# A change to a kernel

A Trainium2 kernel in raw Bass. Each change is traced through the code before it is run; then its result is given, and at the end why.

## The inputs

The reference program's inputs, by name, type and shape:

~~~text
x: float32 [2, 2048, 640]
ctx_2048: float32 [2, 77, 1024]
fside_Bx4x4_0: float32 [2, 4, 4]
L0_xattn_w_q: float32 [640, 640]
L0_xattn_w_k: float32 [1024, 640]
L0_xattn_w_v: float32 [1024, 640]
L0_xattn_w_k_ip: float32 [1024, 640]
L0_xattn_w_v_ip: float32 [1024, 640]
L0_xattn_w_out: float32 [640, 640]
L0_xattn_b_out: float32 [640]
~~~

## The kernel

This version passes the check below.

~~~python
from contextlib import ExitStack
import concourse.bass as bass
from concourse import mybir
F32 = mybir.dt.float32
F32R = mybir.dt.float32r
ALU = mybir.AluOpType
ACT = mybir.ActivationFunctionType
AX_X = mybir.AxisListType.X
P = 128
BATCH, SEQ, D, C = 2, 2048, 640, 1024
HEADS, DH = 20, 32
DUMMY, IP = 4, 4
TOKENS = 77
TEXT = TOKENS - DUMMY - IP
IMG = DUMMY + IP
IMG_PAD = 32
CTX_COLS = 2 * TEXT + IMG_PAD
BOXES = 4
GRID_W, GRID_H = 64, 32
NEG = -10000.0
SCALE = float(DH) ** -0.5
KD = D // P
KC = C // P
HG = P // DH
GW = HG * TOKENS
W = 512
QT = W // P
TILES = SEQ // W
UNITS = BATCH * TILES * KD
PER_TURN = BATCH * KD
AHEAD_Q, AHEAD_S = 2, 1
LATE = KD - 2
BEHIND_OUT = KD
def xattn_kernel(nc, x, ctx, bbox, grid, eye, w_q, w_k, w_v, w_k_ip, w_v_ip, w_out, b_out, out):
    es = ExitStack()
    at = {}
    top = [-(-nc.sbuf_base // 32) * 32]
    def sb(name, shape, dt=F32):
        at[name] = top[0]
        n = 4
        for s in shape[1:]:
            n *= s
        top[0] += -(-n // 32) * 32
        assert top[0] <= nc.sbuf_usable_end, (name, top[0], nc.sbuf_usable_end)
        return nc.alloc_sbuf_tensor_at(name, shape, dt, offset=at[name])
    def over(name, owner, shape, offset=0):
        return nc.alloc_sbuf_tensor_at(name, shape, F32, offset=at[owner] + offset)
    def sem(name):
        return es.enter_context(nc.semaphore(name))
    with es:
        stage = sb("stage", [P, KD, D])
        x_hi = sb("x_hi", [P, BATCH, KD, W], F32R)
        x_lo = sb("x_lo", [P, BATCH, KD, W], F32R)
        wq_hi = sb("wq_hi", [P, KD, D], F32R)
        wq_lo = sb("wq_lo", [P, KD, D], F32R)
        wo_hi = sb("wo_hi", [P, KD, D], F32R)
        wo_lo = sb("wo_lo", [P, KD, D], F32R)
        k_hi = sb("k_hi", [P, BATCH, KD, GW], F32R)
        k_lo = sb("k_lo", [P, BATCH, KD, GW], F32R)
        v = sb("v", [P, BATCH, D])
        q_hi = sb("q_hi", [P, 2, W], F32R)
        q_lo = sb("q_lo", [P, 2, W], F32R)
        prob = sb("prob", [P, 2, QT, GW])
        prob_t = sb("prob_t", [P, HG, W])
        o_hi = sb("o_hi", [P, BATCH, KD, W], F32R)
        o_lo = sb("o_lo", [P, BATCH, KD, W], F32R)
        res = sb("res", [P, 2, W])
        eye_sb = sb("eye_sb", [P, P + BATCH * IMG])
        ident = eye_sb[:, 0:P]
        fold = eye_sb[:, P:P + BATCH * IMG]
        mask = sb("mask", [P, BATCH, TILES, QT, IMG])
        bias = sb("bias", [P, KD])
        box = sb("box", [P, BATCH, BOXES, 4])
        grid_sb = sb("grid_sb", [P, 1 + TILES * QT])
        text_max = sb("text_max", [P, 2, QT, HG])
        img_max = sb("img_max", [P, 2, QT, HG])
        den = sb("den", [P, 2, 2, QT * HG])
        rden = sb("rden", [P, 2, 2, QT * HG])
        half, second = [P, KC // 2, D], KD * W * 4
        wk_raw = over("wk_raw0", "x_hi", half, second), over("wk_raw1", "x_lo", half, second)
        wki_raw = over("wki_raw0", "wo_hi", half), over("wki_raw1", "wo_lo", half)
        wv_raw = over("wv_raw0", "o_hi", half), over("wv_raw1", "o_lo", half)
        wvi_raw = over("wvi_raw0", "o_hi", half, second), over("wvi_raw1", "o_lo", half, second)
        ctx_sb = over("ctx_sb", "prob_t", [P, KC, CTX_COLS])
        img_part = over("img_part", "prob_t", [P, D], KC * CTX_COLS * 4)
        vt = over("vt", "prob", [P, KD, BATCH, TOKENS], QT * GW * 4)
        assert KC * CTX_COLS + D <= HG * W and KD * BATCH * TOKENS <= QT * GW
        ps = es.enter_context(nc.psum_tensor("ps", [P, 8, 512], F32))
        Q_BANK, OUT_BANK, T_BANK, O_BANK = 4, 5, 6, 7
        stage_loaded = [sem(f"stage_loaded{k}") for k in range(KD)]
        stage_hi = sem("stage_hi")
        stage_lo = sem("stage_lo")
        small_loaded = sem("small_loaded")
        ctx_loaded = sem("ctx_loaded")
        raw_loaded = {n: [sem(f"{n}_loaded{h}") for h in range(2)] for n in ("wk", "wki", "wv", "wvi")}
        zeroed = sem("zeroed")
        part_made = sem("part_made")
        part_copied = sem("part_copied")
        pad_zeroed = sem("pad_zeroed")
        mask_step = sem("mask_step")
        kt_made = sem("kt_made")
        k_hi_done = sem("k_hi_done")
        k_lo_done = sem("k_lo_done")
        vt_made = sem("vt_made")
        vt_copied = sem("vt_copied")
        v_made = sem("v_made")
        v_copied = sem("v_copied")
        q_made = sem("q_made")
        q_hi_done = sem("q_hi_done")
        q_lo_done = sem("q_lo_done")
        scores_made = sem("scores_made")
        scores_used = sem("scores_used")
        text_max_done = sem("text_max_done")
        img_max_done = sem("img_max_done")
        shifted = sem("shifted")
        exp_done = sem("exp_done")
        sums_done = sem("sums_done")
        rden_done = sem("rden_done")
        prob_done = sem("prob_done")
        t_made = sem("t_made")
        t_copied = sem("t_copied")
        o_made = sem("o_made")
        o_hi_done = sem("o_hi_done")
        o_lo_done = sem("o_lo_done")
        out_made = sem("out_made")
        res_loaded = [sem(f"res_loaded{k}") for k in range(2)]
        late_loaded = [sem(f"late_loaded{k}") for k in range(LATE)]
        finished = sem("finished")
        stored = [sem(f"stored{k}") for k in range(2)]
        def num(i, c, each=1, plus=0):
            return i * (each * PER_TURN) + (each * c + plus)
        def place(i, c):
            return (c // KD) % BATCH, i + c // PER_TURN, c % KD
        def turns(eng, prologue, step, epilogue):
            prologue()
            for c in range(KD):
                step(0, c)
            with eng.Fori(0, (UNITS - PER_TURN) // PER_TURN) as i:
                for c in range(KD, KD + PER_TURN):
                    step(i, c)
            for c in range(UNITS - KD, UNITS):
                step(0, c)
            epilogue()
        def exists(i, c):
            return not isinstance(i, int) or 0 <= c < UNITS
        def is_late(i, c):
            return isinstance(i, int) and c >= UNITS - LATE
        def out_tile(i, c):
            if is_late(i, c):
                k = c - (UNITS - LATE)
                return stage[:, k, 0:W], late_loaded[k], 16
            return res[:, c % 2, :], res_loaded[c % 2], i * (16 * PER_TURN // 2) + 16 * (c // 2 + 1)
        G_WQ, G_X0, G_X1, G_WO = range(4)
        def x_group(c):
            return c // KD + 2 if c // KD >= 2 else G_X0 + c // KD
        def stage_jobs(i, c):
            at = c % KD
            if at < 3:
                return [("x", c - at + KD + k) for k in (2 * at, 2 * at + 1) if k < KD and exists(i, c - at + KD)]
            if isinstance(i, int) and c < KD:
                return [("w_out", k) for k in ((0, 1, 2) if at == 3 else (3, 4))]
            return []
        def load_raw(eng, name, pair, src):
            for h in range(2):
                eng.dma_start(pair[h][:, :, :],
                              src[4 * h:4 * h + 4].rearrange("k p n -> p k n")).then_inc(raw_loaded[name][h], 16)
        block = es.enter_context(nc.Block())
        @block.sync
        def _(sp):
            def load(group, kt, dst_w, src, turn=0):
                job = group * KD + kt
                if group >= 1:
                    sp.wait_ge(stage_lo, turn + job - KD + 1)
                sp.dma_start(stage[:, kt, 0:dst_w], src).then_inc(stage_loaded[kt], 16)
            def residual(i, c):
                tile, loaded, _ = out_tile(i, c)
                if (not isinstance(i, int) or c >= 2) and not is_late(i, c):
                    sp.wait_ge(stored[c % 2], i * (16 * PER_TURN // 2) + 16 * (c // 2))
                sp.dma_start(tile, x[num(i, c)]).then_inc(loaded, 16)
            def store(i, c):
                sp.wait_ge(finished, num(i, c, 1, 1))
                sp.dma_start(out[num(i, c)], out_tile(i, c)[0]).then_inc(stored[c % 2], 16)
            def prologue():
                sp.dma_start(ctx_sb[:, :, :], ctx).then_inc(ctx_loaded, 16)
                load_raw(sp, "wk", wk_raw, w_k)
                load_raw(sp, "wki", wki_raw, w_k_ip)
                sp.dma_start(box[:, :, :, :], bbox).then_inc(small_loaded, 16)
                sp.dma_start(grid_sb[:, :], grid).then_inc(small_loaded, 16)
                sp.dma_start(bias[:, :], b_out).then_inc(small_loaded, 16)
                sp.dma_start(eye_sb[:, :], eye).then_inc(small_loaded, 16)
                for kt in range(KD):
                    load(G_WQ, kt, D, w_q[kt])
                for kt in range(KD):
                    load(G_X0, kt, W, x[kt])
            def step(i, c):
                for what, k in stage_jobs(i, c):
                    if what == "x":
                        load(x_group(k), k % KD, W, x[num(i, k)], turn=i * PER_TURN)
                    else:
                        load(G_WO, k, D, w_out[k])
                if exists(i, c - BEHIND_OUT + 1):
                    residual(i, c - BEHIND_OUT + 1)
                if exists(i, c - BEHIND_OUT):
                    store(i, c - BEHIND_OUT)
            def epilogue():
                for c in range(UNITS - KD + 1, UNITS):
                    residual(0, c)
                for c in range(UNITS - KD, UNITS):
                    store(0, c)
                for k in range(2):
                    sp.wait_ge(stored[k], 16 * (UNITS // 2))
            turns(sp, prologue, step, epilogue)
        @block.gpsimd
        def _(pool):
            def low(group, kt, turn, width, raw_chunk, hi, lo):
                job = group * KD + kt
                pool.wait_ge(stage_hi, turn + job + 1)
                nc.gpsimd.tensor_tensor(lo, raw_chunk, hi.bitcast(F32), ALU.subtract).then_inc(stage_lo, 1)
            def x_low(i, c):
                b, _, kt = place(i, c)
                low(x_group(c), kt, i * PER_TURN, W, stage[:, kt, 0:W], x_hi[:, b, kt, :], x_lo[:, b, kt, :])
            def prologue():
                for kt in range(KD):
                    low(G_WQ, kt, 0, D, stage[:, kt, :], wq_hi[:, kt, :], wq_lo[:, kt, :])
                for kt in range(KD):
                    x_low(0, kt)
            def step(i, c):
                par = c % 2
                pool.wait_ge(rden_done, num(i, c, 1, 1))
                e = prob[:, par, :, :].rearrange("p q (h k) -> p (q h) k", k=TOKENS)
                nc.gpsimd.tensor_tensor(e[:, :, 0:TEXT], e[:, :, 0:TEXT],
                                        rden[:, par, 0, :].unsqueeze(2).to_broadcast([P, QT * HG, TEXT]), ALU.mult)
                nc.gpsimd.tensor_tensor(e[:, :, TEXT:TOKENS], e[:, :, TEXT:TOKENS],
                                        rden[:, par, 1, :].unsqueeze(2).to_broadcast([P, QT * HG, IMG]),
                                        ALU.mult).then_inc(prob_done, 1)
                for what, k in stage_jobs(i, c):
                    if what == "x":
                        x_low(i, k)
                    else:
                        low(G_WO, k, 0, D, stage[:, k, :], wo_hi[:, k, :], wo_lo[:, k, :])
            turns(pool, prologue, step, lambda: None)
        @block.scalar
        def _(act):
            def high(group, kt, turn, i16, raw_chunk, hi):
                act.wait_ge(stage_loaded[kt], i16 + 16 * (group + 1))
                nc.scalar.activation(hi, raw_chunk, ACT.Copy).then_inc(stage_hi, 1)
            def x_high(i, c):
                b, _, kt = place(i, c)
                if not isinstance(i, int) or c >= 2 * KD:
                    act.wait_ge(q_made, num(i, (c // KD - 1) * KD))
                high(x_group(c), kt, i * PER_TURN, i * (16 * BATCH), stage[:, kt, 0:W], x_hi[:, b, kt, :])
            def q_high(i, c):
                act.wait_ge(q_made, num(i, c, 1, 1))
                if not isinstance(i, int) or c >= 2:
                    act.wait_ge(scores_made, num(i, c - 2, 2, 2))
                nc.scalar.activation(q_hi[:, c % 2, :], ps[:, Q_BANK, :], ACT.Copy, scale=SCALE).then_inc(q_hi_done, 1)
            def exp(i, c):
                act.wait_ge(shifted, num(i, c, 1, 1))
                nc.scalar.activation(prob[:, c % 2, :, :], prob[:, c % 2, :, :], ACT.Exp).then_inc(exp_done, 1)
            def prologue():
                copy_part(0)
                act.wait_ge(zeroed, 1)
                for g in range(KD):
                    act.wait_ge(kt_made, g + 1)
                    for j in range(HG):
                        rows = slice(DH * j, DH * j + DH)
                        last = nc.scalar.activation(
                            k_hi[rows, :, g, TOKENS * j:TOKENS * j + TOKENS],
                            ps[rows, g, 0:BATCH * TOKENS].rearrange("p (b n) -> p b n", b=BATCH), ACT.Copy)
                    last.then_inc(k_hi_done, 1)
                for kt in range(KD):
                    high(G_WQ, kt, 0, 0, stage[:, kt, :], wq_hi[:, kt, :])
                load_raw(act, "wv", wv_raw, w_v)
                load_raw(act, "wvi", wvi_raw, w_v_ip)
                for kt in range(KD):
                    x_high(0, kt)
                q_high(0, 0)
                q_high(0, 1)
                exp(0, 0)
                copy_part(1)
                for g in range(KD):
                    act.wait_ge(vt_made, g + 1)
                    nc.scalar.activation(vt[:, g, :, :],
                                         ps[:, g, 0:BATCH * TOKENS].rearrange("p (b n) -> p b n", b=BATCH),
                                         ACT.Copy).then_inc(vt_copied, 1)
                act.wait_ge(v_made, 1)
                for b in range(BATCH):
                    nc.scalar.activation(v[0:TOKENS, b, 0:512], ps[0:TOKENS, OUT_BANK + b, :], ACT.Copy)
                nc.scalar.activation(v[0:TOKENS, :, 512:D],
                                     ps[0:TOKENS, OUT_BANK + 2, 0:BATCH * P].rearrange("p (b n) -> p b n", b=BATCH),
                                     ACT.Copy).then_inc(v_copied, 1)
            def copy_part(n):
                act.wait_ge(part_made, n + 1)
                nc.scalar.activation(img_part[:, 0:512], ps[:, T_BANK, :], ACT.Copy)
                nc.scalar.activation(img_part[:, 512:D], ps[:, O_BANK, 0:D - 512], ACT.Copy).then_inc(part_copied, 1)
            def step(i, c):
                b, t, g = place(i, c)
                if exists(i, c + AHEAD_Q):
                    q_high(i, c + AHEAD_Q)
                for j in range(HG):
                    act.wait_ge(t_made, num(i, c, HG, j + 1))
                    if j == 0:
                        if isinstance(i, int) and c == 0:
                            act.wait_ge(pad_zeroed, 1)
                        else:
                            act.wait_ge(o_made, num(i, c))
                    nc.scalar.activation(prob_t[0:TOKENS, j, :], ps[0:TOKENS, T_BANK + j % 2, :], ACT.Copy).then_inc(t_copied, 1)
                    if j == 0 and exists(i, c + AHEAD_S):
                        exp(i, c + AHEAD_S)
                for what, k in stage_jobs(i, c):
                    if what == "x":
                        x_high(i, k)
                    else:
                        high(G_WO, k, 0, 0, stage[:, k, :], wo_hi[:, k, :])
                act.wait_ge(o_made, num(i, c, 1, 1))
                if not isinstance(i, int) or c >= 2 * KD:
                    act.wait_ge(out_made, num(i, (c // KD - 1) * KD))
                nc.scalar.activation(o_hi[:, b, g, :], ps[:, O_BANK, :], ACT.Copy).then_inc(o_hi_done, 1)
            turns(act, prologue, step, lambda: None)
        @block.vector
        def _(dve):
            def q_low(i, c):
                dve.wait_ge(q_hi_done, num(i, c, 1, 1))
                nc.vector.scalar_tensor_tensor(out=q_lo[:, c % 2, :], in0=ps[:, Q_BANK, :], scalar=SCALE,
                                               in1=q_hi[:, c % 2, :].bitcast(F32), op0=ALU.mult,
                                               op1=ALU.subtract).then_inc(q_lo_done, 1)
            def shift_pair(i, c, p):
                b, t, g = place(i, c)
                par, qs = c % 2, slice(2 * p, 2 * p + 2)
                s = ps[:, qs, 0:GW].rearrange("p q (h k) -> p q h k", k=TOKENS)
                e = prob[:, par, qs, :].rearrange("p q (h k) -> p q h k", k=TOKENS)
                dve.wait_ge(scores_made, num(i, c, 2, p + 1))
                nc.vector.tensor_reduce(text_max[:, par, qs, :], s[:, :, :, 0:TEXT], AX_X, ALU.max).then_inc(text_max_done, 1)
                if p == 0 and (not isinstance(i, int) or c >= 2):
                    dve.wait_ge(t_made, num(i, c - 2, HG, HG))
                nc.vector.tensor_tensor(e[:, :, :, TEXT:TOKENS], s[:, :, :, TEXT:TOKENS],
                                        mask[:, b, t, qs, :].unsqueeze(2).to_broadcast([P, 2, HG, IMG]), ALU.add)
                dve.wait_ge(text_max_done, num(i, c, 2, p + 1))
                nc.vector.tensor_tensor(e[:, :, :, 0:TEXT], s[:, :, :, 0:TEXT],
                                        text_max[:, par, qs, :].unsqueeze(3).to_broadcast([P, 2, HG, TEXT]),
                                        ALU.subtract).then_inc(scores_used, 1)
            def shift_img(i, c):
                par = c % 2
                e = prob[:, par, :, :].rearrange("p q (h k) -> p (q h) k", k=TOKENS)[:, :, TEXT:TOKENS]
                m = img_max[:, par, :, :].rearrange("p q h -> p (q h)")
                dve.wait_ge(scores_used, num(i, c, 2, 2))
                nc.vector.tensor_reduce(m, e, AX_X, ALU.max).then_inc(img_max_done, 1)
                dve.wait_ge(img_max_done, num(i, c, 1, 1))
                nc.vector.tensor_tensor(e, e, m.unsqueeze(2).to_broadcast([P, QT * HG, IMG]),
                                        ALU.subtract).then_inc(shifted, 1)
            def sums(i, c):
                par = c % 2
                e = prob[:, par, :, :].rearrange("p q (h k) -> p (q h) k", k=TOKENS)
                dve.wait_ge(exp_done, num(i, c, 1, 1))
                nc.vector.tensor_reduce(den[:, par, 0, :], e[:, :, 0:TEXT], AX_X, ALU.add)
                nc.vector.tensor_reduce(den[:, par, 1, :], e[:, :, TEXT:TOKENS], AX_X, ALU.add).then_inc(sums_done, 1)
                dve.wait_ge(sums_done, num(i, c, 1, 1))
                if not isinstance(i, int) or c >= 2:
                    dve.wait_ge(prob_done, num(i, c - 2, 1, 1))
                nc.vector.reciprocal(rden[:, par, :, :], den[:, par, :, :]).then_inc(rden_done, 1)
            def finish(i, c, bank=OUT_BANK):
                tile, loaded, n = out_tile(i, c)
                dve.wait_ge(out_made, num(i, c, 1, 1))
                dve.wait_ge(loaded, n)
                nc.vector.scalar_tensor_tensor(out=tile, in0=ps[:, bank, :],
                                               scalar=bias[:, c % KD:c % KD + 1], in1=tile,
                                               op0=ALU.add, op1=ALU.add).then_inc(finished, 1)
            def masks():
                steps = [0]
                def then(ins):
                    steps[0] += 1
                    ins.then_inc(mask_step, 1)
                    dve.wait_ge(mask_step, steps[0])
                blocks = [P, TILES * QT, BOXES]
                gx = grid_sb[:, 0:1].unsqueeze(2).to_broadcast(blocks)
                gy = grid_sb[:, 1:].unsqueeze(2).to_broadcast(blocks)
                inside = prob[:, 0, 0, 0:BATCH * TILES * QT * BOXES].rearrange("p (b t m) -> p b t m", b=BATCH, m=BOXES)
                test = prob[:, 0, 1, 0:BATCH * TILES * QT * BOXES].rearrange("p (b t m) -> p b t m", b=BATCH, m=BOXES)
                any_in = prob[:, 0, 2, 0:BATCH * TILES * QT].rearrange("p (b t) -> p b t", b=BATCH)
                dve.wait_ge(small_loaded, 64)
                for b in range(BATCH):
                    edge = [box[:, b, :, k].unsqueeze(1).to_broadcast(blocks) for k in range(4)]
                    then(nc.vector.tensor_tensor(inside[:, b], gx, edge[0], ALU.is_ge))
                    for coord, side, op in ((gx, 2, ALU.is_le), (gy, 1, ALU.is_ge), (gy, 3, ALU.is_le)):
                        then(nc.vector.tensor_tensor(test[:, b], coord, edge[side], op))
                        then(nc.vector.tensor_tensor(inside[:, b], inside[:, b], test[:, b], ALU.mult))
                    m = mask[:, b, :, :, :].rearrange("p t q k -> p (t q) k")
                    then(nc.vector.tensor_scalar(m[:, :, DUMMY:IMG], inside[:, b], -NEG, NEG, ALU.mult, ALU.add))
                    then(nc.vector.tensor_reduce(any_in[:, b], inside[:, b], AX_X, ALU.max))
                    then(nc.vector.tensor_scalar(m[:, :, 0:DUMMY],
                                                 any_in[:, b].unsqueeze(2).to_broadcast([P, TILES * QT, DUMMY]),
                                                 NEG, None, ALU.mult))
            def prologue():
                nc.vector.memset(k_hi[:, :, :, :].bitcast(F32), 0.0)
                nc.vector.memset(k_lo[:, :, :, :].bitcast(F32), 0.0)
                nc.vector.memset(v[:, :, :], 0.0).then_inc(zeroed, 1)
                masks()
                dve.wait_ge(zeroed, 1)
                for g in range(KD):
                    dve.wait_ge(k_hi_done, g + 1)
                    for j in range(HG):
                        rows = slice(DH * j, DH * j + DH)
                        cols = slice(TOKENS * j, TOKENS * j + TOKENS)
                        last = nc.vector.tensor_tensor(
                            k_lo[rows, :, g, cols],
                            ps[rows, g, 0:BATCH * TOKENS].rearrange("p (b n) -> p b n", b=BATCH),
                            k_hi[rows, :, g, cols].bitcast(F32), ALU.subtract)
                    last.then_inc(k_lo_done, 1)
                q_low(0, 0)
                shift_pair(0, 0, 0)
                q_low(0, 1)
                shift_pair(0, 0, 1)
                shift_img(0, 0)
                sums(0, 0)
                dve.wait_ge(v_made, 1)
                nc.vector.memset(prob_t[64:P, :, :], 0.0).then_inc(pad_zeroed, 1)
            def step(i, c):
                if exists(i, c + AHEAD_S):
                    shift_pair(i, c + AHEAD_S, 0)
                if exists(i, c - 1):
                    o_low(i, c - 1)
                if exists(i, c + AHEAD_S):
                    shift_pair(i, c + AHEAD_S, 1)
                    shift_img(i, c + AHEAD_S)
                if exists(i, c + AHEAD_Q):
                    q_low(i, c + AHEAD_Q)
                if exists(i, c + AHEAD_S):
                    sums(i, c + AHEAD_S)
                if exists(i, c - BEHIND_OUT):
                    finish(i, c - BEHIND_OUT)
            def o_low(i, c):
                b, t, g = place(i, c)
                dve.wait_ge(o_hi_done, num(i, c, 1, 1))
                nc.vector.tensor_tensor(o_lo[:, b, g, :], ps[:, O_BANK, :], o_hi[:, b, g, :].bitcast(F32),
                                        ALU.subtract).then_inc(o_lo_done, 1)
            def epilogue():
                o_low(0, UNITS - 1)
                for c in range(UNITS - KD, UNITS):
                    finish(0, c, c - (UNITS - KD))
            turns(dve, prologue, step, epilogue)
        @block.tensor
        def _(pe):
            whole = range(3 * KD)
            def three_pass(bank, w_hi, w_lo, m_hi, m_lo, b, g, part):
                cols = slice(P * g, P * g + P)
                steps = [s for kt in range(KD) for s in ((w_hi, m_hi, kt), (w_hi, m_lo, kt), (w_lo, m_hi, kt))]
                for n in part:
                    w, m, kt = steps[n]
                    last = nc.tensor.matmul(ps[:, bank, :], w[:, kt, cols], m[:, b, kt, :],
                                            start=(n == 0), stop=(n == len(steps) - 1))
                return last
            def make_q(i, c, part):
                b, t, g = place(i, c)
                if part[0] == 0:
                    if not isinstance(i, int) or c >= 1:
                        pe.wait_ge(q_lo_done, num(i, c))
                    if g == 0:
                        pe.wait_ge(stage_lo, (i * PER_TURN) + (x_group(c) + 1) * KD)
                last = three_pass(Q_BANK, wq_hi, wq_lo, x_hi, x_lo, b, g, part)
                if part[-1] == 3 * KD - 1:
                    last.then_inc(q_made, 1)
            def make_scores(i, c, p):
                b, t, g = place(i, c)
                if p == 0:
                    pe.wait_ge(q_lo_done, num(i, c, 1, 1))
                if not isinstance(i, int) or c >= 1:
                    pe.wait_ge(scores_used, num(i, c - 1, 2, p + 1))
                for q in (2 * p, 2 * p + 1):
                    blk = slice(P * q, P * q + P)
                    o = ps[:, q, 0:GW]
                    nc.tensor.matmul(o, q_hi[:, c % 2, blk], k_hi[:, b, g, :], start=True, stop=False)
                    nc.tensor.matmul(o, q_hi[:, c % 2, blk], k_lo[:, b, g, :], start=False, stop=False)
                    last = nc.tensor.matmul(o, q_lo[:, c % 2, blk], k_hi[:, b, g, :], start=False, stop=True)
                last.then_inc(scores_made, 1)
            def transpose(i, c, j):
                if j == 0:
                    pe.wait_ge(prob_done, num(i, c, 1, 1))
                    if not isinstance(i, int) or c >= 1:
                        pe.wait_ge(t_copied, num(i, c - 1, HG, HG - 1))
                elif j == 1:
                    if not isinstance(i, int) or c >= 1:
                        pe.wait_ge(o_lo_done, num(i, c))
                else:
                    pe.wait_ge(t_copied, num(i, c, HG, j - 1))
                for q in range(QT):
                    last = nc.tensor.transpose(ps[0:TOKENS, T_BANK + j % 2, P * q:P * q + P],
                                               prob[:, c % 2, q, TOKENS * j:TOKENS * j + TOKENS], ident)
                last.then_inc(t_made, 1)
            def make_o(i, c):
                b, t, g = place(i, c)
                pe.wait_ge(t_copied, num(i, c, HG, HG))
                for j in range(HG):
                    last = nc.tensor.matmul(ps[DH * j:DH * j + DH, O_BANK, :],
                                            v[:, b, P * g + DH * j:P * g + DH * j + DH], prob_t[:, j, :],
                                            start=True, stop=True)
                last.then_inc(o_made, 1)
            def make_out(i, c, part):
                b, t, g = place(i, c)
                if part[0] == 0:
                    if g == 0:
                        pe.wait_ge(o_lo_done, num(i, c, 1, KD))
                        if c // KD % BATCH == 0:
                            pe.wait_ge(stage_lo, (G_WO + 1) * KD)
                    if not isinstance(i, int) or c >= 1:
                        pe.wait_ge(finished, num(i, c))
                last = three_pass(OUT_BANK, wo_hi, wo_lo, o_hi, o_lo, b, g, part)
                if part[-1] == 3 * KD - 1:
                    last.then_inc(out_made, 1)
            def make_last(kt):
                pe.wait_ge(o_lo_done, UNITS - KD + kt + 1)
                for g in range(KD):
                    last = three_pass(g, wo_hi, wo_lo, o_hi, o_lo, BATCH - 1, g, whole[3 * kt:3 * kt + 3])
                    if kt == KD - 1:
                        last.then_inc(out_made, 1)
            def image_part(n, name, raw):
                for kt in range(KC):
                    if kt % 4 == 0:
                        pe.wait_ge(raw_loaded[name][kt // 4], 16)
                    rows = slice(IMG_PAD * (kt % 4), IMG_PAD * (kt % 4) + IMG_PAD)
                    for bank, cols in ((T_BANK, slice(0, 512)), (O_BANK, slice(512, D))):
                        last = nc.tensor.matmul(ps[rows, bank, 0:cols.stop - cols.start],
                                                ctx_sb[:, kt, BATCH * TEXT:CTX_COLS], raw[kt // 4][:, kt % 4, cols],
                                                start=(kt < 4), stop=(kt >= 4))
                last.then_inc(part_made, 1)
            def project_ctx(n, name, raw, name_ip, raw_ip, made):
                banks = [ps[:, g, 0:BATCH * TOKENS].rearrange("p (b n) -> p b n", b=BATCH) for g in range(KD)]
                for half in range(2):
                    pe.wait_ge(raw_loaded[name][half], 16)
                    for g in range(KD):
                        for kt in range(KC // 2 * half, KC // 2 * (half + 1)):
                            text = ctx_sb[:, kt, 0:BATCH * TEXT].rearrange("p (b n) -> p b n", b=BATCH)
                            nc.tensor.matmul(banks[g][:, :, 0:TEXT], raw[half][:, kt % 4, P * g:P * g + P], text,
                                             start=(kt == 0), stop=(kt == KC - 1))
                image_part(n, name_ip, raw_ip)
                pe.wait_ge(part_copied, n + 1)
                pe.wait_ge(small_loaded, 64)
                for g in range(KD):
                    nc.tensor.matmul(banks[g][:, :, TEXT:TOKENS], img_part[:, P * g:P * g + P],
                                     fold.rearrange("p (b n) -> p b n", b=BATCH),
                                     start=True, stop=True).then_inc(made, 1)
            def prologue():
                pe.wait_ge(ctx_loaded, 16)
                project_ctx(0, "wk", wk_raw, "wki", wki_raw, kt_made)
                pe.wait_ge(k_lo_done, KD)
                make_q(0, 0, whole)
                make_scores(0, 0, 0)
                make_q(0, 1, whole)
                make_scores(0, 0, 1)
                pe.wait_ge(scores_used, 2)
                pe.wait_ge(q_lo_done, 2)
                project_ctx(1, "wv", wv_raw, "wvi", wvi_raw, vt_made)
                pe.wait_ge(vt_copied, KD)
                for b in range(BATCH):
                    for g in range(KD):
                        bank, col = (OUT_BANK + b, P * g) if g < 4 else (OUT_BANK + 2, P * b)
                        last = nc.tensor.transpose(ps[0:TOKENS, bank, col:col + P], vt[:, g, b, :], ident)
                last.then_inc(v_made, 1)
            def step(i, c):
                if exists(i, c + AHEAD_S):
                    make_scores(i, c + AHEAD_S, 0)
                if exists(i, c + AHEAD_Q):
                    make_q(i, c + AHEAD_Q, whole[0:8])
                if exists(i, c + AHEAD_S):
                    make_scores(i, c + AHEAD_S, 1)
                if exists(i, c + AHEAD_Q):
                    make_q(i, c + AHEAD_Q, whole[8:15])
                if isinstance(i, int) and c == 0:
                    pe.wait_ge(v_copied, 1)
                if isinstance(i, int) and c == UNITS - 1:
                    pe.wait_ge(scores_used, 2 * UNITS)
                    pe.wait_ge(q_lo_done, UNITS)
                    make_last(0)
                    make_last(1)
                for j in range(HG):
                    transpose(i, c, j)
                    if exists(i, c - BEHIND_OUT):
                        make_out(i, c - BEHIND_OUT, whole[4 * j:min(4 * j + 4, 15)])
                make_o(i, c)
            def epilogue():
                for kt in range(2, KD):
                    make_last(kt)
            turns(pe, prologue, step, epilogue)
def kernel(x, ctx_2048, fside_Bx4x4_0, L0_xattn_w_q, L0_xattn_w_k, L0_xattn_w_v, L0_xattn_w_k_ip,
           L0_xattn_w_v_ip, L0_xattn_w_out, L0_xattn_b_out):
    import numpy as np
    import concourse.bacc as bacc
    from concourse.bass_utils import run_bass_kernel_spmd
    xs = np.arange(GRID_W, dtype=np.float32) / np.float32(GRID_W - 1)
    ys = np.arange(GRID_H, dtype=np.float32) / np.float32(GRID_H - 1)
    p = np.arange(P)
    blocks = np.arange(TILES * QT)
    grid = np.concatenate([xs[p % GRID_W][:, None], ys[2 * blocks[None, :] + p[:, None] // GRID_W]], axis=1)
    def chunks(w):
        return np.asarray(w).reshape(-1, P, D)
    tokens = np.asarray(ctx_2048).reshape(BATCH, TOKENS, KC, P).transpose(3, 2, 0, 1)
    text = tokens[:, :, :, 0:TEXT].reshape(P, KC, BATCH * TEXT)
    image = tokens[:, :, :, TEXT:].reshape(P, KC, BATCH * IMG)
    arrays = {
        "x": np.asarray(x).reshape(BATCH, TILES, W, KD, P).transpose(1, 0, 3, 4, 2).reshape(UNITS, P, W),
        "ctx": np.concatenate([text, image, np.zeros((P, KC, IMG_PAD - BATCH * IMG), np.float32)], axis=2),
        "bbox": np.broadcast_to(np.asarray(fside_Bx4x4_0)[None], (P, BATCH, BOXES, 4)),
        "grid": grid,
        "eye": np.concatenate([np.eye(P), (p % IMG_PAD)[:, None] == np.arange(BATCH * IMG)], axis=1).astype(np.float32),
        "w_q": chunks(L0_xattn_w_q), "w_k": chunks(L0_xattn_w_k), "w_v": chunks(L0_xattn_w_v),
        "w_k_ip": chunks(L0_xattn_w_k_ip), "w_v_ip": chunks(L0_xattn_w_v_ip), "w_out": chunks(L0_xattn_w_out),
        "b_out": np.asarray(L0_xattn_b_out).reshape(KD, P).T,
    }
    arrays = {k: np.ascontiguousarray(a) for k, a in arrays.items()}
    nc = bacc.Bacc("TRN2", target_bir_lowering=False, num_devices=1)
    args = {k: nc.dram_tensor(f"in_{k}", a.shape, F32, kind="ExternalInput").ap() for k, a in arrays.items()}
    out = nc.dram_tensor("out_tiles", (UNITS, P, W), F32, kind="ExternalOutput").ap()
    xattn_kernel(nc, **args, out=out)
    r = run_bass_kernel_spmd(nc, [{f"in_{k}": a for k, a in arrays.items()}], core_ids=[0])
    got = np.asarray(r.results[0]["out_tiles"])
    return np.ascontiguousarray(got.reshape(TILES, BATCH, KD, P, W).transpose(1, 0, 4, 2, 3).reshape(BATCH, SEQ, D))
~~~

## The check

Each version is built for the chip and then run in the instruction-level simulator with its race detector on. The run must end, and the outputs must be finite and agree with the reference within bounds. A version can fail by a data race, a semaphore race, a deadlock, NaN or inf, wrong values, a read of memory that it has not written, or a refusal by the build. The simulator fills memory that was never written with NaN and refuses most reads of bytes that still belong to an earlier tile. The race detector takes semaphore waits and drains, with what follows from them, as order. Queue order serves between TensorE's matmuls and transposes, except in the row-tile case below; on another engine it does not order a compute instruction's write after an earlier compute instruction's read, whatever the distance. It also counts as data races, when nothing orders them, two engines on one PSUM bank and 32-partition quadrant, reads included; two matmuls from different row tiles of one tiling mode into one bank and quadrant; and two Pool instructions in which different Q7 cores both read or both write the same 16 partitions, the cores being counted from each operand's start partition. A wait on an engine's compute instruction covers its earlier compute instructions. Most reads of SBUF or PSUM bytes last written under another tensor's name are refused, padding included.

## Change 1, to the kernel above

~~~diff
--- before.py
+++ after.py
@@ -82,11 +82,17 @@
         wv_raw = over("wv_raw0", "o_hi", half), over("wv_raw1", "o_lo", half)
         wvi_raw = over("wvi_raw0", "o_hi", half, second), over("wvi_raw1", "o_lo", half, second)
         ctx_sb = over("ctx_sb", "prob_t", [P, KC, CTX_COLS])
-        img_part = over("img_part", "prob_t", [P, D], KC * CTX_COLS * 4)
-        vt = over("vt", "prob", [P, KD, BATCH, TOKENS], QT * GW * 4)
-        assert KC * CTX_COLS + D <= HG * W and KD * BATCH * TOKENS <= QT * GW
+        img_part = over("img_part", "wo_hi", [P, D], KC // 2 * D * 4)
+        vt = over("vt", "x_lo", [P, KD, BATCH, TOKENS], second)
+        assert KC * CTX_COLS <= HG * W and KC // 2 + 1 <= KD
         ps = es.enter_context(nc.psum_tensor("ps", [P, 8, 512], F32))
         Q_BANK, OUT_BANK, T_BANK, O_BANK = 4, 5, 6, 7
+        K_PLACES = [(bank, 0) for bank in (0, 1, 2, 3, OUT_BANK)]
+        V_PLACES = [((OUT_BANK, O_BANK)[g // 3], g % 3 * BATCH * TOKENS) for g in range(KD)]
+        PART_COL = 512 - (D - 512)
+        def projected(places, g):
+            bank, col = places[g]
+            return ps[:, bank, col:col + BATCH * TOKENS].rearrange("p (b n) -> p b n", b=BATCH)
         stage_loaded = [sem(f"stage_loaded{k}") for k in range(KD)]
         stage_hi = sem("stage_hi")
         stage_lo = sem("stage_lo")
@@ -181,17 +187,19 @@
                 sp.wait_ge(finished, num(i, c, 1, 1))
                 sp.dma_start(out[num(i, c)], out_tile(i, c)[0]).then_inc(stored[c % 2], 16)
             def prologue():
+                for kt in range(KD):
+                    load(G_WQ, kt, D, w_q[kt])
                 sp.dma_start(ctx_sb[:, :, :], ctx).then_inc(ctx_loaded, 16)
-                load_raw(sp, "wk", wk_raw, w_k)
-                load_raw(sp, "wki", wki_raw, w_k_ip)
                 sp.dma_start(box[:, :, :, :], bbox).then_inc(small_loaded, 16)
                 sp.dma_start(grid_sb[:, :], grid).then_inc(small_loaded, 16)
                 sp.dma_start(bias[:, :], b_out).then_inc(small_loaded, 16)
                 sp.dma_start(eye_sb[:, :], eye).then_inc(small_loaded, 16)
-                for kt in range(KD):
-                    load(G_WQ, kt, D, w_q[kt])
+                load_raw(sp, "wk", wk_raw, w_k)
                 for kt in range(KD):
                     load(G_X0, kt, W, x[kt])
+                load_raw(sp, "wki", wki_raw, w_k_ip)
+                load_raw(sp, "wv", wv_raw, w_v)
+                load_raw(sp, "wvi", wvi_raw, w_v_ip)
             def step(i, c):
                 for what, k in stage_jobs(i, c):
                     if what == "x":
@@ -222,8 +230,6 @@
             def prologue():
                 for kt in range(KD):
                     low(G_WQ, kt, 0, D, stage[:, kt, :], wq_hi[:, kt, :], wq_lo[:, kt, :])
-                for kt in range(KD):
-                    x_low(0, kt)
             def step(i, c):
                 par = c % 2
                 pool.wait_ge(rden_done, num(i, c, 1, 1))
@@ -258,31 +264,27 @@
                 act.wait_ge(shifted, num(i, c, 1, 1))
                 nc.scalar.activation(prob[:, c % 2, :, :], prob[:, c % 2, :, :], ACT.Exp).then_inc(exp_done, 1)
             def prologue():
+                for kt in range(KD):
+                    high(G_WQ, kt, 0, 0, stage[:, kt, :], wq_hi[:, kt, :])
+                for kt in range(KD):
+                    x_high(0, kt)
+                q_high(0, 0)
                 copy_part(0)
                 act.wait_ge(zeroed, 1)
                 for g in range(KD):
                     act.wait_ge(kt_made, g + 1)
                     for j in range(HG):
                         rows = slice(DH * j, DH * j + DH)
-                        last = nc.scalar.activation(
-                            k_hi[rows, :, g, TOKENS * j:TOKENS * j + TOKENS],
-                            ps[rows, g, 0:BATCH * TOKENS].rearrange("p (b n) -> p b n", b=BATCH), ACT.Copy)
+                        last = nc.scalar.activation(k_hi[rows, :, g, TOKENS * j:TOKENS * j + TOKENS],
+                                                    projected(K_PLACES, g)[rows], ACT.Copy)
                     last.then_inc(k_hi_done, 1)
-                for kt in range(KD):
-                    high(G_WQ, kt, 0, 0, stage[:, kt, :], wq_hi[:, kt, :])
-                load_raw(act, "wv", wv_raw, w_v)
-                load_raw(act, "wvi", wvi_raw, w_v_ip)
-                for kt in range(KD):
-                    x_high(0, kt)
-                q_high(0, 0)
                 q_high(0, 1)
                 exp(0, 0)
+            def copy_v():
                 copy_part(1)
                 for g in range(KD):
-                    act.wait_ge(vt_made, g + 1)
-                    nc.scalar.activation(vt[:, g, :, :],
-                                         ps[:, g, 0:BATCH * TOKENS].rearrange("p (b n) -> p b n", b=BATCH),
-                                         ACT.Copy).then_inc(vt_copied, 1)
+                    act.wait_ge(vt_made, KD if V_PLACES[g][0] == O_BANK else 3)
+                    nc.scalar.activation(vt[:, g, :, :], projected(V_PLACES, g), ACT.Copy).then_inc(vt_copied, 1)
                 act.wait_ge(v_made, 1)
                 for b in range(BATCH):
                     nc.scalar.activation(v[0:TOKENS, b, 0:512], ps[0:TOKENS, OUT_BANK + b, :], ACT.Copy)
@@ -292,11 +294,14 @@
             def copy_part(n):
                 act.wait_ge(part_made, n + 1)
                 nc.scalar.activation(img_part[:, 0:512], ps[:, T_BANK, :], ACT.Copy)
-                nc.scalar.activation(img_part[:, 512:D], ps[:, O_BANK, 0:D - 512], ACT.Copy).then_inc(part_copied, 1)
+                nc.scalar.activation(img_part[:, 512:D], ps[:, O_BANK, PART_COL:], ACT.Copy).then_inc(part_copied, 1)
             def step(i, c):
                 b, t, g = place(i, c)
                 if exists(i, c + AHEAD_Q):
                     q_high(i, c + AHEAD_Q)
+                if isinstance(i, int) and c == 0:
+                    exp(0, AHEAD_S)
+                    copy_v()
                 for j in range(HG):
                     act.wait_ge(t_made, num(i, c, HG, j + 1))
                     if j == 0:
@@ -305,7 +310,7 @@
                         else:
                             act.wait_ge(o_made, num(i, c))
                     nc.scalar.activation(prob_t[0:TOKENS, j, :], ps[0:TOKENS, T_BANK + j % 2, :], ACT.Copy).then_inc(t_copied, 1)
-                    if j == 0 and exists(i, c + AHEAD_S):
+                    if j == 0 and exists(i, c + AHEAD_S) and not (isinstance(i, int) and c == 0):
                         exp(i, c + AHEAD_S)
                 for what, k in stage_jobs(i, c):
                     if what == "x":
@@ -395,6 +400,12 @@
                 nc.vector.memset(k_lo[:, :, :, :].bitcast(F32), 0.0)
                 nc.vector.memset(v[:, :, :], 0.0).then_inc(zeroed, 1)
                 masks()
+                dve.wait_ge(stage_lo, KD)
+                for kt in range(KD):
+                    dve.wait_ge(stage_hi, KD + kt + 1)
+                    nc.vector.tensor_tensor(x_lo[:, 0, kt, :], stage[:, kt, 0:W], x_hi[:, 0, kt, :].bitcast(F32),
+                                            ALU.subtract).then_inc(stage_lo, 1)
+                q_low(0, 0)
                 dve.wait_ge(zeroed, 1)
                 for g in range(KD):
                     dve.wait_ge(k_hi_done, g + 1)
@@ -402,18 +413,14 @@
                         rows = slice(DH * j, DH * j + DH)
                         cols = slice(TOKENS * j, TOKENS * j + TOKENS)
                         last = nc.vector.tensor_tensor(
-                            k_lo[rows, :, g, cols],
-                            ps[rows, g, 0:BATCH * TOKENS].rearrange("p (b n) -> p b n", b=BATCH),
+                            k_lo[rows, :, g, cols], projected(K_PLACES, g)[rows],
                             k_hi[rows, :, g, cols].bitcast(F32), ALU.subtract)
                     last.then_inc(k_lo_done, 1)
-                q_low(0, 0)
+                q_low(0, 1)
                 shift_pair(0, 0, 0)
-                q_low(0, 1)
                 shift_pair(0, 0, 1)
                 shift_img(0, 0)
                 sums(0, 0)
-                dve.wait_ge(v_made, 1)
-                nc.vector.memset(prob_t[64:P, :, :], 0.0).then_inc(pad_zeroed, 1)
             def step(i, c):
                 if exists(i, c + AHEAD_S):
                     shift_pair(i, c + AHEAD_S, 0)
@@ -426,6 +433,9 @@
                     q_low(i, c + AHEAD_Q)
                 if exists(i, c + AHEAD_S):
                     sums(i, c + AHEAD_S)
+                if isinstance(i, int) and c == 0:
+                    dve.wait_ge(part_made, 2)
+                    nc.vector.memset(prob_t[64:P, :, :], 0.0).then_inc(pad_zeroed, 1)
                 if exists(i, c - BEHIND_OUT):
                     finish(i, c - BEHIND_OUT)
             def o_low(i, c):
@@ -517,44 +527,48 @@
                     if kt % 4 == 0:
                         pe.wait_ge(raw_loaded[name][kt // 4], 16)
                     rows = slice(IMG_PAD * (kt % 4), IMG_PAD * (kt % 4) + IMG_PAD)
-                    for bank, cols in ((T_BANK, slice(0, 512)), (O_BANK, slice(512, D))):
-                        last = nc.tensor.matmul(ps[rows, bank, 0:cols.stop - cols.start],
+                    for bank, at, cols in ((T_BANK, 0, slice(0, 512)), (O_BANK, PART_COL, slice(512, D))):
+                        last = nc.tensor.matmul(ps[rows, bank, at:at + cols.stop - cols.start],
                                                 ctx_sb[:, kt, BATCH * TEXT:CTX_COLS], raw[kt // 4][:, kt % 4, cols],
                                                 start=(kt < 4), stop=(kt >= 4))
                 last.then_inc(part_made, 1)
-            def project_ctx(n, name, raw, name_ip, raw_ip, made):
-                banks = [ps[:, g, 0:BATCH * TOKENS].rearrange("p (b n) -> p b n", b=BATCH) for g in range(KD)]
-                for half in range(2):
-                    pe.wait_ge(raw_loaded[name][half], 16)
-                    for g in range(KD):
-                        for kt in range(KC // 2 * half, KC // 2 * (half + 1)):
-                            text = ctx_sb[:, kt, 0:BATCH * TEXT].rearrange("p (b n) -> p b n", b=BATCH)
-                            nc.tensor.matmul(banks[g][:, :, 0:TEXT], raw[half][:, kt % 4, P * g:P * g + P], text,
-                                             start=(kt == 0), stop=(kt == KC - 1))
-                image_part(n, name_ip, raw_ip)
+            def project_text(places, name, raw, g, half):
+                pe.wait_ge(raw_loaded[name][half], 16)
+                for kt in range(KC // 2 * half, KC // 2 * (half + 1)):
+                    text = ctx_sb[:, kt, 0:BATCH * TEXT].rearrange("p (b n) -> p b n", b=BATCH)
+                    nc.tensor.matmul(projected(places, g)[:, :, 0:TEXT], raw[half][:, kt % 4, P * g:P * g + P],
+                                     text, start=(kt == 0), stop=(kt == KC - 1))
+            def project_image(places, n, name, raw, made):
+                image_part(n, name, raw)
                 pe.wait_ge(part_copied, n + 1)
                 pe.wait_ge(small_loaded, 64)
                 for g in range(KD):
-                    nc.tensor.matmul(banks[g][:, :, TEXT:TOKENS], img_part[:, P * g:P * g + P],
+                    nc.tensor.matmul(projected(places, g)[:, :, TEXT:TOKENS], img_part[:, P * g:P * g + P],
                                      fold.rearrange("p (b n) -> p b n", b=BATCH),
                                      start=True, stop=True).then_inc(made, 1)
             def prologue():
                 pe.wait_ge(ctx_loaded, 16)
-                project_ctx(0, "wk", wk_raw, "wki", wki_raw, kt_made)
+                for half in range(2):
+                    for g in range(KD):
+                        project_text(K_PLACES, "wk", wk_raw, g, half)
+                make_q(0, 0, whole)
+                project_image(K_PLACES, 0, "wki", wki_raw, kt_made)
+                make_q(0, 1, whole)
                 pe.wait_ge(k_lo_done, KD)
-                make_q(0, 0, whole)
                 make_scores(0, 0, 0)
-                make_q(0, 1, whole)
                 make_scores(0, 0, 1)
-                pe.wait_ge(scores_used, 2)
-                pe.wait_ge(q_lo_done, 2)
-                project_ctx(1, "wv", wv_raw, "wvi", wvi_raw, vt_made)
+                for g in range(KD):
+                    for half in range(2):
+                        project_text(V_PLACES, "wv", wv_raw, g, half)
+            def finish_v():
+                project_image(V_PLACES, 1, "wvi", wvi_raw, vt_made)
                 pe.wait_ge(vt_copied, KD)
                 for b in range(BATCH):
                     for g in range(KD):
                         bank, col = (OUT_BANK + b, P * g) if g < 4 else (OUT_BANK + 2, P * b)
                         last = nc.tensor.transpose(ps[0:TOKENS, bank, col:col + P], vt[:, g, b, :], ident)
                 last.then_inc(v_made, 1)
+                pe.wait_ge(v_copied, 1)
             def step(i, c):
                 if exists(i, c + AHEAD_S):
                     make_scores(i, c + AHEAD_S, 0)
@@ -565,7 +579,7 @@
                 if exists(i, c + AHEAD_Q):
                     make_q(i, c + AHEAD_Q, whole[8:15])
                 if isinstance(i, int) and c == 0:
-                    pe.wait_ge(v_copied, 1)
+                    finish_v()
                 if isinstance(i, int) and c == UNITS - 1:
                     pe.wait_ge(scores_used, 2 * UNITS)
                     pe.wait_ge(q_lo_done, UNITS)
~~~

### Trace

1. The diff, in order.
 - `img_part` moves to `wo_hi` + 10240 B, and `vt` to `x_lo` + `second`. New are `K_PLACES`, `V_PLACES`, `PART_COL` and `projected`.
 - SP: w_q goes first, x goes before wki, and wv/wvi move here from ACT.
 - Pool: the first five `x_low` go; DVE gets them, incrementing `stage_lo`.
 - ACT: `high(G_WQ)`, `x_high(0, kt)` and `q_high(0, 0)` go first. `copy_v` moves into step 0 after an early `exp(0, AHEAD_S)`.
 - DVE: `q_low(0, 0)` precedes `k_lo`, and the `prob_t` memset moves to step 0 behind `part_made` 2.
 - PE: `project_ctx` is split, V text ends the prologue, `finish_v` sits in step 0, and the waits `scores_used` 2 and `q_lo_done` 2 go.

2. Places. `wo_hi` has 5·640·4 = 12800 B. `wki_raw0` takes 10240 and `img_part` 2560, an exact fit. `second` = 5·512·4 = 10240; `vt` is 5·2·77·4 = 3080 B in the batch-1 half of `x_lo`, over `wk_raw1`. `ctx_sb` is 8·170·4 = 5440 of the 8192 B in `prob_t`. No allocation grows. `V_PLACES` gives bank 5 columns 0, 154, 308 (end 462) and bank 7 columns 0, 154 (end 308). `PART_COL` = 384, so the image part at 384..511 of bank 7 is disjoint. `at` in `image_part` is local to that function and does not touch the dict.

3. Can `stage_lo` be met by the wrong engine? Pool adds 1..5 for w_q. DVE holds `dve.wait_ge(stage_lo, KD)` before its own five, so 6..10 are DVE's. Pool's 11th comes in step 0 after `pool.wait_ge(rden_done, num(i, c, 1, 1))`; DVE makes that in `sums(0, 0)`, after its x_lo work. The increments are totally ordered. SP's X0 loads wait for 1..5 and X1 loads for 6 upward; the latter cover the new DVE reads of `stage`. PE's `make_q(0, 0)` waits 10, which carries `x_hi` through `stage_hi` and `wq_lo` through DVE's wait on 5.

4. The DVE subtraction reads `stage[:, kt, 0:W]` and `x_hi` after `stage_hi` ≥ 6+kt. ACT waited on the load before that. The output is float32r from a fp32 difference, as in `k_lo`. All operands are SBUF at partition 0, so the different-quadrant hazard does not apply. Batch 0 of `x_lo` has no overlay.

5. Startup progress. ACT splits w_q, Pool lowers it, SP's x loads follow, and ACT reaches `stage_hi` 10. DVE finishes masks (`small_loaded` 64 was issued before the x loads) and raises `stage_lo` to 10. PE does K text, then `make_q(0, 0)`, giving `q_made` 1. ACT's `q_high(0, 0)` releases `q_low(0, 0)`, and so `make_q(0, 1)`. Meanwhile `part_made` 1 feeds `copy_part(0)`, then `kt_made`, `k_hi`, `k_lo`. Does ACT block on `q_high(0, 1)` before something PE needs for it? PE issues `make_q(0, 1)` before `pe.wait_ge(k_lo_done, KD)`, needing `q_lo_done` 1 from DVE and `part_copied` 1 from ACT. Both are met, so no cycle arises.

6. K banks. Text for g=4 moved from bank 4 to bank 5, leaving bank 4 to q. ACT reads bank g after `kt_made` g+1, and DVE after `k_hi_done` g+1, when ACT has moved to another bank. `make_q(0, 1)` writes only bank 4. Scores into 0..3 wait for `k_lo_done` 5. V text into 5 and 7 follows that same wait; bank 7's K part was released by `part_copied` 1.

7. The removed waits guarded V text in banks 0..4. V is now in 5 and 7. `make_scores(0, 1, p)` itself waits `scores_used` 1 and 2 and `q_lo_done` 2, and `make_q(0, 2)` waits `q_lo_done` 2. Nothing is left uncovered.

8. Accumulation in shared V banks. The Trainium skill's PSUM page states that a first matmul clears written bits for the whole bank in its quadrants, so open groups would be broken. `for g in range(KD): for half in range(2)` completes the eight matmuls of each g before the next starts. The image part comes later: in bank 7, kt 0..3 start in four different quadrants and kt 4..7 add in them, with nothing between in those banks. The final fold matmuls are single. Data of finished groups survives a clear of bits.

9. Step 0 progress. PE: scores of c=1, q of c=2, then `finish_v`. ACT: `q_high(0, 2)` needs `q_made` 3 and `scores_made` 2, `exp(0, 1)` needs `shifted` 2; all inputs precede `finish_v` on PE. Then `copy_part(1)` gives `part_copied` 2. DVE: pairs, `shift_img`, `q_low(0, 2)`, `sums(0, 1)` on `exp_done` 2, then `part_made` 2 and memset. ACT's j=0 copy waits `pad_zeroed`, which does not depend on `v_made`. The loop over j skips the second `exp` by its new condition, so `exp_done` is not counted twice.

10. ACT reads bank 5 for g 0..2 after `vt_made` 3, though g=0 alone would need 1. The larger count matters: PE then writes only bank 7 while ACT reads bank 5. Bank 7 waits for 5. PE's transposes into 5, 6, 7 wait `vt_copied` 5, and the first two of those banks' part copies were awaited through `part_copied` 2. Correction: only bank 6 and bank 7 held part data; bank 5 rests on `vt_copied` alone. `pe.wait_ge(v_copied, 1)` now ends `finish_v`, before the probability transposes.

11. Overlay lifetimes. Does Pool's batch-1 `x_low` overwrite `vt` before PE reads it? It waits `stage_hi` 11; ACT makes that in step 0 after `copy_v`, which waited `v_made`. The old `wk_raw1` reads precede ACT's `vt` write through `vt_made`. Second `img_part` write: ACT had waited `kt_made` 5, so the K fold is done. `wo_hi` is rewritten at c=3, after `vt_made` 5, and `wo_lo` by Pool behind that split.

12. Is the memset early? It covers `ctx_sb`, last read by `image_part(1)`; V text precedes it on PE, and `part_made` is on its last matmul. `img_part` is no longer there. Rows 0..63 are rewritten by ACT after `pad_zeroed`, so no byte read as `prob_t` keeps the ctx name. `x_lo`, `wo_hi` and `o_hi` are wholly rewritten before reading. wv/wvi land in `o_hi`/`o_lo` bytes with no earlier user, each half behind its own semaphore.

13. Later steps keep their counts: `stage_jobs`, `out_tile` and loop increments are unchanged, and the special branches need integer i with c = 0, so the loop and the tail (c = 35..39) do not see them.

14. No fault stands. The riskiest new access is `vt` in `x_lo` against Pool's step-0 batch-1 writes; `act.wait_ge(v_made, 1)` ahead of `x_high` and Pool's `stage_hi` wait close it. The forecast is a pass.

Verdict before the run: it passes the check (chance of passing: 88 in 100).

### Result

The version passed the check.

## Why change 1 passed

A near version failed with a data race:

~~~text
PsumBankConflict: PSUM bank conflict (core 0): Activation READ(ps) and the earlier PE WRITE(ps) both use PSUM bank 5, partitions 0-31, and nothing orders them: the earlier instruction is PE instruction #189 and engine Activation is only synchronized with PE instructions through #187.
Prior Instruction I-2170 :  PE Matmult out=[dt.float32@ps_set+2937:[[4096, 128], [77, 2], [1, 8]]] in=[dt.float32@eye_sb_66_set+128:[[144, 128], [1, 16]], dt.float32@img_part_84_set+256:[[640, 128], [1, 128]]] start_tensor_calc=True stop_tensor_calc=True tile_size=(128, 128) tile_position=(0, 0)  update:S[vt_made]++1
[cut]
~~~

From that version to this one:

~~~diff
--- before.py
+++ after.py
@@ -284,5 +284,5 @@
                 copy_part(1)
                 for g in range(KD):
-                    act.wait_ge(vt_made, g + 1)
+                    act.wait_ge(vt_made, KD if V_PLACES[g][0] == O_BANK else 3)
                     nc.scalar.activation(vt[:, g, :, :], projected(V_PLACES, g), ACT.Copy).then_inc(vt_copied, 1)
                 act.wait_ge(v_made, 1)
~~~

The place where the near version broke is V's projection. `V_PLACES` puts g = 0, 1, 2 in bank 5 and g = 3, 4 in bank 7, where the passing kernel gave each g its own bank, so that `act.wait_ge(vt_made, g + 1)` was enough.

With shared banks that wait covers ACT's data but not its bank: once the count is 1, ACT may read bank 5 while PE still writes g = 1 and 2 there. The message shows this. Its output offset 2937 is bank 5 (2560) plus 377, that is column 308 plus TEXT = 69, and `img_part` offset 256 is 2·128: the fold matmul of g = 2. ACT is synchronized only through #187, likely g = 0's fold, so the read is likely the first `vt` copy; the cut message does not print it.

The line `act.wait_ge(vt_made, KD if V_PLACES[g][0] == O_BANK else 3)` waits for the last writer of each bank: 3 for bank 5, 5 for bank 7. While ACT reads bank 5, PE's remaining folds go to bank 7.

The deciding rule, two engines on one PSUM bank and quadrant, comes from the message and also stands on the Trainium skill's PSUM page, which lists reads as well as writes and makes disjoint columns no defence.

On a chip. No chip run of this version is shown, and a pass in the simulator leaves that open.

The trace in hindsight. The forecast was right. Step 10 decided it: "The larger count matters: PE then writes only bank 7 while ACT reads bank 5". Its own phrase "the first two of those banks' part copies" is false, since the parts lie in banks 6 and 7, the last two of 5, 6, 7; the step corrects this itself. Step 11's "`wo_hi` is rewritten at c=3" holds only for chunks 0 to 2: `stage_jobs` gives chunks 3 and 4 at c = 4, and `img_part` lies under chunk 4, so its bytes are rewritten one step later than stated, which does no harm. Step 14 ranked the `vt` overlay in `x_lo` as riskiest, while the near run failed at step 10's wait. The pass settles, for the simulator, the doubts about startup progress (5, 9) and overlay lifetimes (11, 12). No step rested on left-out lines.

To carry over. When a change packs several matmul results into one PSUM bank and quadrant, check that another engine's first read of that bank waits for the last write into it, not only for the columns it reads, or that each write it does not wait for waits for that read.
